# A change to a kernel

A Trainium2 kernel in Tile. Each change is traced through the code before it is run; then its result is given, and at the end why.

## The kernel

This version passes the check below. Lines that stand in the diff are not repeated here, as marked.

~~~python
# ... lines 1 to 3 stand in the diff
from concourse import mybir
from concourse.bass import ts
from concourse.masks import make_identity
from concourse._compat import with_exitstack
F32 = mybir.dt.float32
I32 = mybir.dt.int32
AF = mybir.ActivationFunctionType
# ... lines 11 to 16 stand in the diff
NH = 16
# ... lines 18 to 23 stand in the diff
    x, ctx_in, cond = a["x"], a["ctx_1024"], a["cond_1024"]
    B, N, _ = x.shape
    S = ctx_in.shape[1]
    NT = N // P
    MLP = a["L1_xcond_W_mlp1"].shape[1]
    MC = MLP // P
    const = ctx.enter_context(tc.tile_pool(name="const", bufs=1))
    xpool = ctx.enter_context(tc.tile_pool(name="xres", bufs=1))
    wpool = ctx.enter_context(tc.tile_pool(name="weights", bufs=5))
    rowp = ctx.enter_context(tc.tile_pool(name="rows", bufs=2))
    small = ctx.enter_context(tc.tile_pool(name="small", bufs=4))
    def load_w(name, u, rows=False, pool=wpool):
        t = pool.tile([P, KC, H], F32, tag="w", name=f"w_{name}_{u}")
        w = a[name]
        src = w[ts(u, H), :] if rows else w[:, ts(u, H)]
# ... lines 39 to 57 stand in the diff
        col_at[name] = n_cols
        n_cols += n
    bcol = const.tile([P, n_cols], F32, name="bcol")
    mod_q = const.tile([P, 8, B], F32, name="mod_q")
    mod_kv = const.tile([P, 8, B], F32, name="mod_kv")
    mod_l1 = const.tile([P, 24, B], F32, name="mod_l1")
    csT = const.tile([P, KC, B], F32, name="csT")
    gate_a = const.tile([B, H], F32, name="gate_a")
    gate_m = const.tile([B, H], F32, name="gate_m")
    def bias_cols(name, n=1, at=0):
        c = col_at[name] + at
        return bcol[:, c : c + n]
    def mod_unit(wname, bname, u, dst, psp, tag, gate=None, plus_one=False):
        w = load_w(wname, u)
        ps = psp.tile([P, H], F32, tag=tag, name=f"mod_ps_{wname}_{u}")
        if gate is not None:
            for k in range(KC):
                nc.tensor.matmul(
                    ps[:B, :], lhsT=csT[:, k, :], rhs=w[:, k, :],
                    start=(k == 0), stop=(k == KC - 1),
                )
            b_row = load_row(bname, u, "bv", parts=B)
            nc.vector.tensor_tensor(gate, ps[:B, :], b_row, ALU.add)
            return
        for j in range(KC):
            for k in range(KC):
                nc.tensor.matmul(
                    ps[:, j * B : (j + 1) * B], lhsT=w[:, k, ts(j, P)], rhs=csT[:, k, :],
                    start=(k == 0), stop=(k == KC - 1),
                )
        d = dst[:, KC * u : KC * (u + 1), :]
        nc.vector.tensor_tensor(
            d,
            ps[:, : KC * B].rearrange("p (j b) -> p j b", b=B),
            bias_cols(bname, KC, KC * u).unsqueeze(2).to_broadcast([P, KC, B]),
            ALU.add,
        )
        if plus_one:
            nc.vector.tensor_scalar(d, d, 1.0, None, ALU.add)
    xr = [None] * B
    with tc.tile_pool(name="setup", bufs=1) as sp, tc.tile_pool(
        name="setup_ps", bufs=2, space=PSUM
    ) as spp:
        c_sb = sp.tile([B, H], F32, name="c_sb")
        nc.sync.dma_start(out=c_sb, in_=cond)
        brow = sp.tile([n_cols, P], F32, name="brow")
        for name, n in col_names:
            at = col_at[name]
            nc.sync.dma_start(
                out=brow[at : at + n, :],
                in_=a[name][0 : n * P].rearrange("(c p) -> c p", p=P),
            )
        cs = sp.tile([B, H], F32, name="cs")
        nc.scalar.activation(cs, c_sb, AF.Silu)
# ... lines 112 to 117 stand in the diff
        nc.vector.tensor_copy(csT.rearrange("p k b -> p (k b)"), cp[:, : KC * B])
        mod_unit("L0_xcond_Wss_kv", "L0_xcond_bss_kv", 0, mod_kv, spp, "ps", plus_one=True)
        mod_unit("L0_xcond_Wss_kv", "L0_xcond_bss_kv", 1, mod_kv, spp, "ps")
        mod_unit("L0_xcond_Wss_q", "L0_xcond_bss_q", 0, mod_q, spp, "ps", plus_one=True)
        mod_unit("L0_xcond_Wss_q", "L0_xcond_bss_q", 1, mod_q, spp, "ps")
        for b in range(B):
            xr[b] = xpool.tile([P, NT, H], F32, name=f"x_{b}")
            nc.sync.dma_start(out=xr[b], in_=x[b].rearrange("(t p) d -> p t d", p=P))
            if b == 0:
                w_l0 = [load_w("L0_xcond_Wkv", 0), load_w("L0_xcond_Wkv", 1),
                        load_w("L0_xcond_Wq", 0), load_w("L0_xcond_Wp", 0)]
    def ln_stats(tiles, rows, eps, nm):
        n = len(tiles)
        mv = small.tile([P, NT, 2], F32, tag="mv", name=f"mv_{nm}")
        for i, t in enumerate(tiles):
            st = small.tile([P, 6], F32, tag="st", name=f"st_{nm}_{i}")
            nc.vector.bn_stats(st[:rows], t)
            nc.vector.bn_aggr(mv[:rows, i, :], st[:rows])
        v = small.tile([P, NT], F32, tag="ln_v", name=f"lnv_{nm}")
        y = small.tile([P, NT], F32, tag="ln_y", name=f"lny_{nm}")
        t = small.tile([P, NT], F32, tag="ln_t", name=f"lnt_{nm}")
        v, y, t = v[:rows, :n], y[:rows, :n], t[:rows, :n]
        nc.vector.tensor_scalar(v, mv[:rows, :n, 1], eps, None, ALU.add)
        nc.vector.tensor_scalar(
            y.bitcast(I32), v.bitcast(I32), -0.5, RSQRT_SEED, ALU.mult, ALU.add
        )
        nc.vector.tensor_scalar(v, v, -0.5, None, ALU.mult)
        for _ in range(4):
            nc.vector.tensor_tensor(t, y, y, ALU.mult)
            nc.vector.tensor_tensor(t, t, v, ALU.mult)
            nc.vector.scalar_tensor_tensor(y, t, 1.5, y, ALU.add, ALU.mult)
        return mv, y
    def normalise(dst, src, mv, y, i, rows):
# ... lines 151 to 163 stand in the diff
                nc.tensor.transpose(pt[:, ts(t, P)], xh[:, t, ts(k, P)], ident)
            o = pool.tile([P, N], F32, tag="xnT", bufs=bufs, name=f"xnT_{nm}{b}_{k}")
            if scale is None:
                nc.scalar.copy(o, pt)
            else:
                nc.scalar.activation(
# ... lines 170 to 186 stand in the diff
        if gate is not None:
            nc.gpsimd.tensor_tensor(tmp, tmp, gate, ALU.mult)
        nc.gpsimd.tensor_tensor(xr[b][:, t, :], xr[b][:, t, :], tmp, ALU.add)
    def gate_rows(gate, b, pool, psp, nm):
        ps = psp.tile([P, H], F32, tag="m", name=f"gate_ps_{nm}{b}")
        nc.tensor.matmul(ps, lhsT=sel[:, b, :], rhs=gate, start=True, stop=True)
# ... lines 193 to 281 stand in the diff
                    mx = small.tile([P, 2, NT], F32, tag="mx", name=f"mx_{nmf}_{i}")
                    nc.vector.tensor_reduce(mx, sv, AX.X, ALU.max)
                    p = work.tile([P, 2, NT, S], F32, tag="p", bufs=4, name=f"p_{nmf}_{i}")
                    nc.vector.tensor_tensor(
# ... lines 286 to 375 stand in the diff
                        sc[h // 2][:, h % 2, :],
                        lhsT=qT[ts(h, HD), ts(t, P)], rhs=kT[ts(h, HD), :],
                        start=True, stop=True,
                    )
                ps = []
# ... lines 381 to 410 stand in the diff
                            po[ts(h, HD), ts(t, P)],
                            lhsT=v[k][:, fc * P + h * HD : fc * P + (h + 1) * HD],
                            rhs=pTs[h // 2][:, h % 2, ts(k, P)],
# ... lines 414 to 453 stand in the diff
                dict(plus_one=False), dict(plus_one=True), dict(gate=gate_m),
# ... lines 455 to 471 stand in the diff
    with tc.tile_pool(name="mlp", bufs=2) as mlp, tc.tile_pool(
        name="mlp_w", bufs=MC // KC - 1
    ) as mlp_w, tc.tile_pool(
        name="ps_mlp", bufs=4, space=PSUM
    ) as ps_p:
        w_m2 += [
# ... lines 478 to 493 stand in the diff
                )
                hT.append(ht)
            g = gate_rows(gate_m, b, mlp, ps_p, "m")
            if b + 1 < B:
                xT = prelude(b + 1)
            for t in range(NT):
                py = ps_p.tile([P, H], F32, tag="m", name=f"y_ps_{b}_{t}")
                for j in range(MC):
                    nc.tensor.matmul(
                        py, lhsT=hT[j][:, ts(t, P)], rhs=w_m2[j // KC][:, j % KC, :],
                        start=(j == 0), stop=(j == MC - 1),
                    )
                add_residual(b, t, py, bo_row, g, mlp, "m")
                nc.sync.dma_start(out=out[b, ts(t, P), :], in_=xr[b][:, t, :])
_INS = [
    "x", "ctx_1024", "cond_1024",
    "L0_xcond_Wq", "L0_xcond_bq", "L0_xcond_Wkv", "L0_xcond_bkv", "L0_xcond_Wp", "L0_xcond_bp",
    "L0_xcond_Wss_q", "L0_xcond_bss_q", "L0_xcond_Wss_kv", "L0_xcond_bss_kv",
    "L1_xcond_W_mod", "L1_xcond_b_mod", "L1_xcond_W_qkv", "L1_xcond_b_qkv",
    "L1_xcond_W_proj", "L1_xcond_b_proj", "L1_xcond_W_qc", "L1_xcond_b_qc",
    "L1_xcond_W_kvc", "L1_xcond_b_kvc", "L1_xcond_W_cproj", "L1_xcond_b_cproj",
    "L1_xcond_W_mlp1", "L1_xcond_b_mlp1", "L1_xcond_W_mlp2", "L1_xcond_b_mlp2",
]
def kernel(**inputs):
    import numpy as _np
    import concourse.bacc as _bacc
    import concourse.tile as _tile
    from concourse import mybir as _mybir
    from concourse.bass_utils import run_bass_kernel_spmd as _run
    nc = _bacc.Bacc("TRN2", target_bir_lowering=False, num_devices=1)
    arrays, args = {}, {}
    for name in _INS:
        v = _np.ascontiguousarray(inputs[name])
        arrays[f"in_{name}_dram"] = v
        args[name] = nc.dram_tensor(
            f"in_{name}_dram", v.shape, _mybir.dt.from_np(v.dtype), kind="ExternalInput"
        ).ap()
    shape = arrays["in_x_dram"].shape
    out = nc.dram_tensor("out_0_dram", shape, _mybir.dt.float32, kind="ExternalOutput").ap()
    with _tile.TileContext(nc) as tc:
        tile_pixart_block(tc, args, out)
    r = _run(nc, [arrays], core_ids=[0])
    return r.results[0]["out_0_dram"]
~~~

## The check

Each version is built for the chip and then run in the instruction-level simulator with its race detector on. The run must end, and the outputs must be finite and agree with the reference within bounds. A version can fail by a data race, a semaphore race, a deadlock, NaN or inf, wrong values, a read of memory that it has not written, or a refusal by the build. The simulator fills memory that was never written with NaN and refuses most reads of bytes that still belong to an earlier tile. Tile gives a tile its slot at its first write; tiles of one tag take their slots in the order in which the code first writes them, while other ready work may be reordered; a deadlock over slots is found when the kernel is built.

## Change 1, to the kernel above

~~~diff
--- before.py
+++ after.py
@@ -1,3 +1,4 @@
+from collections import deque
 from contextlib import ExitStack
 import concourse.bass as bass
 import concourse.tile as tile
@@ -11,6 +12,7 @@
 ALU = mybir.AluOpType
 AX = mybir.AxisListType
 PSUM = bass.MemoryType.PSUM
+ENG = mybir.EngineType
 P = 128
 H = 512
 KC = H // P
@@ -18,6 +20,39 @@
 HD = H // NH
 SCALE = HD ** -0.5
 RSQRT_SEED = float(0x5F3759DF)
+class Filler:
+    def __init__(self):
+        self.q = deque()
+        self.done = set()
+        self.credit = 0.0
+    def add(self, key, gen):
+        self.q.append((key, gen))
+    def step(self):
+        while self.q:
+            key, gen = self.q[0]
+            try:
+                next(gen)
+                return True
+            except StopIteration:
+                self.done.add(key)
+                self.q.popleft()
+        return False
+    def pump(self, n):
+        self.credit += n
+        while self.credit >= 1.0:
+            self.credit -= 1.0
+            if not self.step():
+                self.credit = 0.0
+                return
+    def need(self, key):
+        while key not in self.done:
+            assert self.q, key
+            if not self.step():
+                break
+        assert key in self.done, key
+    def drain(self):
+        while self.step():
+            pass
 @with_exitstack
 def tile_pixart_block(ctx: ExitStack, tc: tile.TileContext, a: dict, out: bass.AP):
     nc = tc.nc
@@ -39,19 +74,17 @@
         nc.sync.dma_start(out=t, in_=src.rearrange("(k p) f -> p k f", p=P))
         return t
     def load_row(name, u, tag, parts=P):
-        t = rowp.tile([parts, H], F32, tag=tag, name=f"row_{name}_{u}")
+        t = rowp.tile([parts, H], F32, tag=tag, bufs=1 if tag == "bv" else 2, name=f"row_{name}_{u}")
         nc.sync.dma_start(out=t, in_=a[name][ts(u, H)].partition_broadcast(parts))
         return t
     ident = const.tile([P, P], F32, name="ident")
     make_identity(nc, ident)
     sel = const.tile([B, B, P], F32, name="sel")
     nc.vector.tensor_copy(sel, ident[:B, :B].unsqueeze(2).to_broadcast([B, B, P]))
-    sel4 = const.tile([4, 4, HD], F32, name="sel4")
-    nc.vector.tensor_copy(sel4, ident[:4, :4].unsqueeze(2).to_broadcast([4, 4, HD]))
     col_names = [
         ("L0_xcond_bss_q", 8), ("L0_xcond_bss_kv", 8), ("L1_xcond_b_mod", 24),
-        ("L0_xcond_bq", 4), ("L0_xcond_bkv", 4), ("L1_xcond_b_qkv", 8),
-        ("L1_xcond_b_qc", 4), ("L1_xcond_b_kvc", 4), ("L1_xcond_b_mlp1", MC),
+        ("L0_xcond_bq", 4), ("L0_xcond_bkv", 8), ("L1_xcond_b_qkv", 12),
+        ("L1_xcond_b_qc", 4), ("L1_xcond_b_kvc", 8), ("L1_xcond_b_mlp1", MC),
     ]
     col_at, n_cols = {}, 0
     for name, n in col_names:
@@ -112,6 +145,10 @@
         bp = spp.tile([P, H], F32, tag="ps", name="bcol_ps")
         nc.tensor.transpose(bp[:, :n_cols], brow, ident[:n_cols, :n_cols])
         nc.vector.tensor_copy(bcol, bp[:, :n_cols])
+        for name in ("L0_xcond_bq", "L1_xcond_b_qkv", "L1_xcond_b_qc"):
+            nc.vector.tensor_scalar(
+                bias_cols(name, KC), bias_cols(name, KC), SCALE, None, ALU.mult
+            )
         cp = spp.tile([P, H], F32, tag="ps", name="csT_ps")
         for k in range(KC):
             nc.tensor.transpose(cp[:, k * B : (k + 1) * B], cs[:, ts(k, P)], ident[:B, :B])
@@ -151,13 +188,12 @@
         nc.vector.tensor_scalar(
             dst, src, mv[:rows, i, 0:1], y[:, i : i + 1], ALU.subtract, ALU.mult
         )
-    def ln_T(b, eps, nm, pool, psp, scale=None, shift=None, bufs=6):
+    def ln_T(b, eps, nm, pool, psp, res, scale=None, shift=None, bufs=5):
         xb = xr[b]
         mv, y = ln_stats([xb[:, t, :] for t in range(NT)], P, eps, f"{nm}{b}")
         xh = pool.tile([P, NT, H], F32, tag="xh", bufs=1, name=f"xh_{nm}{b}")
         for t in range(NT):
             normalise(xh[:, t, :], xb[:, t, :], mv, y, t, P)
-        res = []
         for k in range(KC):
             pt = psp.tile([P, H], F32, tag="t", name=f"lnT_ps_{nm}{b}_{k}")
             for t in range(NT):
@@ -170,17 +206,22 @@
                     o, pt, AF.Identity, bias=shift[:, k, b : b + 1], scale=scale[:, k, b : b + 1]
                 )
             res.append(o)
-        return res
+            yield
     def mm_T(ps, w, j, xT):
         for k in range(KC):
             nc.tensor.matmul(
                 ps, lhsT=w[:, k, ts(j, P)], rhs=xT[k], start=(k == 0), stop=(k == KC - 1)
             )
+            yield
     def mm_N(ps, w, xT, cols):
         for k in range(KC):
             nc.tensor.matmul(
                 ps, lhsT=xT[k][:, cols], rhs=w[:, k, :], start=(k == 0), stop=(k == KC - 1)
             )
+            yield
+    def run(gen):
+        for _ in gen:
+            pass
     def add_residual(b, t, ps, b_row, gate, pool, nm):
         tmp = pool.tile([P, H], F32, tag="res", bufs=2, name=f"res_{nm}{b}_{t}")
         nc.vector.tensor_tensor(tmp, ps, b_row, ALU.add)
@@ -193,89 +234,85 @@
         g = pool.tile([P, H], F32, tag="gate", bufs=1, name=f"gate_{nm}{b}")
         nc.scalar.copy(g, ps)
         return g
-    with tc.tile_pool(name="work", bufs=2) as work, tc.tile_pool(
-        name="ps_s", bufs=2, space=PSUM
-    ) as ps_s, tc.tile_pool(name="ps_m", bufs=2, space=PSUM) as ps_m:
-        def finish_heads(o_ps, sums, nm):
-            rc = small.tile([P, NT, 4], F32, tag="rc", name=f"rc_{nm}")
-            nc.vector.reciprocal(rc, sums)
-            rt = ps_m.tile([P, H], F32, tag="t", name=f"rt_{nm}")
-            for t in range(NT):
-                nc.tensor.transpose(rt[:4, ts(t, P)], rc[:, t, :], ident)
-            rts = work.tile([4, H], F32, tag="rts", bufs=1, name=f"rts_{nm}")
-            nc.vector.tensor_copy(rts, rt[:4, :])
-            bc = ps_m.tile([P, H], F32, tag="m", name=f"bc_{nm}")
-            nc.tensor.matmul(
-                bc, lhsT=sel4.rearrange("k h d -> k (h d)"), rhs=rts, start=True, stop=True
-            )
-            o = work.tile([P, H], F32, tag="oT", bufs=5, name=f"oT_{nm}")
-            nc.scalar.copy(o, bc)
-            nc.vector.tensor_tensor(o, o_ps, o, ALU.mult)
-            return o
-        def cross_phase(nm, eps, w, names, modulated, between=None):
+    with tc.tile_pool(name="ps_s", bufs=2, space=PSUM) as ps_s, tc.tile_pool(
+        name="ps_m", bufs=2, space=PSUM
+    ) as ps_m:
+        def cross_phase(nm, eps, w, names, modulated, work, stack, between=None):
             w_k, w_v, w_q, w_o = w
-            bq, bkv, bv_row, bo_row = names
-            st = [None] * B
-            def prelude(b):
-                cx = work.tile([P, H], F32, tag="v", bufs=5, name=f"cx_{nm}{b}")[:S, :]
+            bq, bkv, bo_row = names
+            R = B * S
+            HB = R // 2
+            kT = work.tile([P, KC, R], F32, tag="ckT", bufs=1, name=f"ckT_{nm}")
+            vs = work.tile([S, B, H], F32, tag="cv", bufs=1, name=f"cv_{nm}")
+            prep = tc.alloc_tile_pool(name=f"prep_{nm}", bufs=2)
+            cT = prep.tile([P, KC, R], F32, tag="cT", bufs=1, name=f"cT_{nm}")
+            for b in range(B):
+                cx = prep.tile([S, H], F32, tag="cx", bufs=2, name=f"cx_{nm}{b}")
                 nc.sync.dma_start(out=cx, in_=ctx_in[b])
                 mv, y = ln_stats([cx], S, eps, f"c{nm}{b}")
                 normalise(cx, cx, mv, y, 0, S)
                 pt = ps_m.tile([P, H], F32, tag="t", name=f"cT_ps_{nm}{b}")
                 for k in range(KC):
                     nc.tensor.transpose(pt[:, ts(k, S)], cx[:, ts(k, P)], ident[:S, :S])
-                cT = work.tile([P, N], F32, tag="kT", bufs=3, name=f"cT_{nm}{b}")
-                cT = cT[:, : KC * S].rearrange("p (k s) -> p k s", s=S)
-                if modulated:
-                    for k in range(KC):
+                for k in range(KC):
+                    d = cT[:, k, ts(b, S)]
+                    if modulated:
                         nc.vector.tensor_scalar(
-                            cT[:, k, :], pt[:, ts(k, S)],
+                            d, pt[:, ts(k, S)],
                             mod_kv[:, k, b : b + 1], mod_kv[:, KC + k, b : b + 1],
                             ALU.mult, ALU.add,
                         )
-                else:
+                if not modulated:
                     nc.vector.tensor_copy(
-                        cT, pt[:, : KC * S].rearrange("p (k s) -> p k s", s=S)
-                    )
-                cTk = [cT[:, k, :] for k in range(KC)]
-                pk = ps_m.tile([P, H], F32, tag="m", name=f"kT_ps_{nm}{b}")
-                for j in range(KC):
-                    mm_T(pk[:, ts(j, S)], w_k, j, cTk)
-                kT = work.tile([P, N], F32, tag="kT", bufs=3, name=f"ckT_{nm}{b}")
-                kT = kT[:, : KC * S].rearrange("p (k s) -> p k s", s=S)
-                nc.vector.tensor_tensor(
-                    kT, pk[:, : KC * S].rearrange("p (k s) -> p k s", s=S),
-                    bias_cols(bkv, KC).unsqueeze(2).to_broadcast([P, KC, S]), ALU.add,
-                )
+                        cT[:, :, ts(b, S)], pt[:, : KC * S].rearrange("p (k s) -> p k s", s=S)
+                    )
                 pv = ps_m.tile([P, H], F32, tag="m", name=f"cv_ps_{nm}{b}")
-                mm_N(pv[:S, :], w_v, cTk, slice(0, S))
-                v = work.tile([P, H], F32, tag="v", bufs=5, name=f"cv_{nm}{b}")[:S, :]
-                nc.vector.tensor_tensor(v, pv[:S, :], bv_row[:S, :], ALU.add)
-                if modulated:
-                    xT = ln_T(b, eps, nm, work, ps_m, mod_q[:, 0:KC, :], mod_q[:, KC:, :])
-                else:
-                    xT = ln_T(b, eps, nm, work, ps_m)
-                st[b] = (kT, v, xT, [])
+                for k in range(KC):
+                    nc.tensor.matmul(
+                        pv[:S, :], lhsT=cT[:, k, ts(b, S)], rhs=w_v[:, k, :],
+                        start=(k == 0), stop=(k == KC - 1),
+                    )
+                nc.scalar.copy(vs[:, b, :], pv[:S, :])
+            for j in range(KC):
+                for g in range(2):
+                    pk = ps_m.tile([P, H], F32, tag="m", name=f"ckT_ps_{nm}{j}_{g}")
+                    for k in range(KC):
+                        nc.tensor.matmul(
+                            pk[:, :HB], lhsT=w_k[:, k, ts(j, P)], rhs=cT[:, k, ts(g, HB)],
+                            start=(k == 0), stop=(k == KC - 1),
+                        )
+                    nc.scalar.activation(
+                        kT[:, j, ts(g, HB)], pk[:, :HB], AF.Identity, bias=bias_cols(bkv, 1, j)
+                    )
+            prep.release()
+            work = stack.enter_context(tc.tile_pool(name=f"work_{nm}", bufs=2))
+            fill = Filler()
+            st = [dict(xT=[], q={}, o=[]) for _ in range(B)]
             def queries(b, fc):
                 pq = ps_m.tile([P, H], F32, tag="m", name=f"q_ps_{nm}{b}_{fc}")
-                mm_T(pq, w_q, fc, st[b][2])
+                yield from mm_T(pq, w_q, fc, st[b]["xT"])
                 qT = work.tile([P, N], F32, tag="qT", bufs=2, name=f"qT_{nm}{b}_{fc}")
-                nc.vector.tensor_scalar(
-                    qT, pq, bias_cols(bq, 1, fc), SCALE, ALU.add, ALU.mult
-                )
-                return qT
-            def scores(b, fc, qT):
+                nc.scalar.activation(
+                    qT, pq, AF.Identity, bias=bias_cols(bq, 1, fc), scale=SCALE
+                )
+                st[b]["q"][fc] = qT
+            def project(b, t):
+                pr = ps_m.tile([P, H], F32, tag="m", name=f"proj_ps_{nm}{b}_{t}")
+                yield from mm_N(pr, w_o, st[b]["o"], ts(t, P))
+                add_residual(b, t, pr, bo_row, None, work, nm)
+                if t == NT - 1 and between is not None:
+                    between(b)
+            def scores(b, fc):
                 nmf = f"{nm}{b}_{fc}"
-                kT = st[b][0]
+                qT = st[b]["q"].pop(fc)
                 sc = [ps_s.tile([P, 2, H], F32, tag="s", name=f"s_{nmf}_{i}") for i in range(2)]
                 for t in range(NT):
                     for h in range(4):
                         nc.tensor.matmul(
                             sc[h // 2][:, h % 2, ts(t, S)],
-                            lhsT=qT[ts(h, HD), ts(t, P)], rhs=kT[ts(h, HD), fc, :],
+                            lhsT=qT[ts(h, HD), ts(t, P)], rhs=kT[ts(h, HD), fc, ts(b, S)],
                             start=True, stop=True,
                         )
-                sums = small.tile([P, NT, 4], F32, tag="sums", name=f"sums_{nmf}")
                 ps = []
                 for i in range(2):
                     sv = sc[i][:, :, : NT * S].rearrange("p r (t s) -> p r t s", s=S)
@@ -286,90 +323,105 @@
                         p, sv, mx.unsqueeze(3).to_broadcast([P, 2, NT, S]), ALU.subtract
                     )
                     nc.scalar.activation(p, p, AF.Exp)
-                    nc.vector.tensor_reduce(
-                        sums[:, :, 2 * i : 2 * i + 2].rearrange("p t r -> p r t"),
-                        p, AX.X, ALU.add,
+                    sm = small.tile([P, 2, NT], F32, tag="sums", name=f"sm_{nmf}_{i}")
+                    nc.vector.tensor_reduce(sm, p, AX.X, ALU.add)
+                    nc.vector.reciprocal(sm, sm)
+                    nc.vector.tensor_tensor(
+                        p, p, sm.unsqueeze(3).to_broadcast([P, 2, NT, S]), ALU.mult
                     )
                     ps.append(p)
-                return ps, sums
-            def outputs(b, fc, ps, sums):
+                return ps
+            def outputs(b, fc, ps):
                 nmf = f"{nm}{b}_{fc}"
                 pTs = []
-                for i in range(2):
-                    pT = work.tile([P, 2, H], F32, tag="pT", bufs=2, name=f"pT_{nmf}_{i}")
-                    for r in range(2):
-                        pp = ps_m.tile([P, H], F32, tag="t", name=f"pT_ps_{nmf}_{i}_{r}")
-                        for t in range(NT):
-                            nc.tensor.transpose(pp[:S, ts(t, P)], ps[i][:, r, t, :], ident)
-                        nc.scalar.copy(pT[:S, r, :], pp[:S, :])
-                    pTs.append(pT)
+                for h in range(4):
+                    if h % 2 == 0:
+                        pTs.append(
+                            work.tile([S, 2, H], F32, tag="pT", bufs=2, name=f"pT_{nmf}_{h}")
+                        )
+                    pp = ps_m.tile([P, H], F32, tag="t", name=f"pT_ps_{nmf}_{h}")
+                    for t in range(NT):
+                        nc.tensor.transpose(pp[:S, ts(t, P)], ps[h // 2][:, h % 2, t, :], ident)
+                    nc.scalar.copy(pTs[-1][:, h % 2, :], pp[:S, :])
+                    fill.pump(1)
                 po = ps_m.tile([P, H], F32, tag="m", name=f"o_ps_{nmf}")
-                v = st[b][1]
                 for h in range(4):
                     nc.tensor.matmul(
                         po[ts(h, HD), :],
-                        lhsT=v[:, fc * P + h * HD : fc * P + (h + 1) * HD],
-                        rhs=pTs[h // 2][:S, h % 2, :],
+                        lhsT=vs[:, b, fc * P + h * HD : fc * P + (h + 1) * HD],
+                        rhs=pTs[h // 2][:, h % 2, :],
                         start=True, stop=True,
                     )
-                st[b][3].append(finish_heads(po, sums, nmf))
-            def tail(b):
-                for t in range(NT):
-                    pr = ps_m.tile([P, H], F32, tag="m", name=f"proj_ps_{nm}{b}_{t}")
-                    mm_N(pr, w_o, st[b][3], ts(t, P))
-                    add_residual(b, t, pr, bo_row, None, work, nm)
-                st[b] = None
-                if between is not None:
-                    between(b)
+                o = work.tile([P, H], F32, tag="oT", bufs=7, name=f"oT_{nmf}")
+                nc.vector.tensor_scalar(o, po, bias_cols(bkv, 1, KC + fc), None, ALU.add)
+                st[b]["o"].append(o)
+            def prelude(b):
+                if modulated:
+                    return ln_T(
+                        b, eps, nm, work, ps_m, st[b]["xT"], mod_q[:, 0:KC, :], mod_q[:, KC:, :]
+                    )
+                return ln_T(b, eps, nm, work, ps_m, st[b]["xT"])
             units = [(b, fc) for b in range(B) for fc in range(KC)]
-            prelude(0)
-            qT, before = queries(0, 0), None
+            run(prelude(0))
+            run(queries(0, 0))
+            fill.done.add(("q", 0, 0))
+            before = None
             for n, (b, fc) in enumerate(units):
-                now = (b, fc, *scores(b, fc, qT))
+                fill.need(("q", b, fc))
+                now = (b, fc, scores(b, fc))
                 if n + 1 < len(units):
-                    if fc == KC - 1:
-                        prelude(b + 1)
-                    qT = queries(*units[n + 1])
+                    fill.add(("q", *units[n + 1]), queries(*units[n + 1]))
+                if fc == 2 and b + 1 < B:
+                    fill.add(("ln", b + 1), prelude(b + 1))
                 if before is not None:
                     outputs(*before)
-                    if fc == 0:
-                        tail(b - 1)
+                if b > 0 and fc < 2:
+                    for t in (2 * fc, 2 * fc + 1):
+                        fill.add(("o", b - 1, t), project(b - 1, t))
+                fill.pump(5)
                 before = now
+            fill.drain()
             outputs(*before)
-            tail(B - 1)
-        def self_phase(w, bv_row, bo_row):
+            for t in range(NT):
+                run(project(B - 1, t))
+        def self_phase(w, bo_row, work):
             w_q, w_k, w_v, w_o = w
-            st = [None] * B
+            fill = Filler()
+            st = [dict(xT=[], v=[], o=[], qk={}) for _ in range(B)]
             def prelude(b):
-                xT = ln_T(
-                    b, 1e-6, "a", work, ps_m, mod_l1[:, KC : 2 * KC, :], mod_l1[:, 0:KC, :]
-                )
-                st[b] = (xT, [], [])
-            def values(b):
-                xT, v, _ = st[b]
-                for t in range(NT):
-                    pv = ps_m.tile([P, H], F32, tag="m", name=f"v_ps_{b}_{t}")
-                    mm_N(pv, w_v, xT, ts(t, P))
-                    vt = work.tile([P, H], F32, tag="v", bufs=5, name=f"v_{b}_{t}")
-                    nc.vector.tensor_tensor(vt, pv, bv_row, ALU.add)
-                    v.append(vt)
+                return ln_T(
+                    b, 1e-6, "a", work, ps_m, st[b]["xT"],
+                    mod_l1[:, KC : 2 * KC, :], mod_l1[:, 0:KC, :],
+                )
+            def values(b, t):
+                pv = ps_m.tile([P, H], F32, tag="m", name=f"v_ps_{b}_{t}")
+                yield from mm_N(pv, w_v, st[b]["xT"], ts(t, P))
+                vt = work.tile([P, H], F32, tag="v", bufs=8, name=f"v_{b}_{t}")
+                nc.scalar.copy(vt, pv)
+                st[b]["v"].append(vt)
             def queries_keys(b, fc):
-                xT = st[b][0]
                 pq = ps_m.tile([P, H], F32, tag="m", name=f"q_ps_a{b}_{fc}")
-                mm_T(pq, w_q, fc, xT)
+                yield from mm_T(pq, w_q, fc, st[b]["xT"])
                 qT = work.tile([P, N], F32, tag="qT", bufs=2, name=f"qT_a{b}_{fc}")
-                nc.vector.tensor_scalar(
-                    qT, pq, bias_cols("L1_xcond_b_qkv", 1, fc), SCALE, ALU.add, ALU.mult
+                nc.scalar.activation(
+                    qT, pq, AF.Identity, bias=bias_cols("L1_xcond_b_qkv", 1, fc), scale=SCALE
                 )
                 pk = ps_m.tile([P, H], F32, tag="m", name=f"k_ps_a{b}_{fc}")
-                mm_T(pk, w_k, fc, xT)
-                kT = work.tile([P, N], F32, tag="kT", bufs=3, name=f"kT_a{b}_{fc}")
-                nc.vector.tensor_scalar(
-                    kT, pk, bias_cols("L1_xcond_b_qkv", 1, KC + fc), None, ALU.add
-                )
-                return qT, kT
-            def scores(b, fc, t, qT, kT, sums):
+                yield from mm_T(pk, w_k, fc, st[b]["xT"])
+                kT = work.tile([P, N], F32, tag="kT", bufs=2, name=f"kT_a{b}_{fc}")
+                nc.scalar.activation(
+                    kT, pk, AF.Identity, bias=bias_cols("L1_xcond_b_qkv", 1, KC + fc)
+                )
+                st[b]["qk"][fc] = (qT, kT)
+            def project(b, t):
+                if t == 0:
+                    st[b]["g"] = gate_rows(gate_a, b, work, ps_m, "a")
+                pr = ps_m.tile([P, H], F32, tag="m", name=f"proj_ps_a{b}_{t}")
+                yield from mm_N(pr, w_o, st[b]["o"], ts(t, P))
+                add_residual(b, t, pr, bo_row, st[b]["g"], work, "a")
+            def scores(b, fc, t):
                 nmt = f"a{b}_{fc}_{t}"
+                qT, kT = st[b]["qk"][fc]
                 sc = [ps_s.tile([P, 2, H], F32, tag="s", name=f"s_{nmt}_{i}") for i in range(2)]
                 for h in range(4):
                     nc.tensor.matmul(
@@ -381,30 +433,37 @@
                 for i in range(2):
                     mx = small.tile([P, 2], F32, tag="nmx", name=f"nmx_{nmt}_{i}")
                     nc.vector.tensor_reduce(mx, sc[i], AX.X, ALU.max, negate=True)
+                    sm = small.tile([P, 2], F32, tag="sums", name=f"sm_{nmt}_{i}")
                     p = work.tile([P, 2, H], F32, tag="p", bufs=4, name=f"p_{nmt}_{i}")
                     for r in range(2):
-                        h = 2 * i + r
                         nc.scalar.activation(
                             p[:, r, :], sc[i][:, r, :], AF.Exp, bias=mx[:, r : r + 1],
-                            accum_out=sums[:, t, h : h + 1],
+                            accum_out=sm[:, r : r + 1],
+                        )
+                    nc.vector.reciprocal(sm, sm)
+                    for r in range(2):
+                        nc.vector.tensor_scalar(
+                            p[:, r, :], p[:, r, :], sm[:, r : r + 1], None, ALU.mult
                         )
                     ps.append(p)
                 return ps
-            def outputs(b, fc, t, ps, po, sums):
+            def outputs(b, fc, t, ps, po):
                 nmt = f"a{b}_{fc}_{t}"
-                v = st[b][1]
+                v = st[b]["v"]
                 pTs = []
-                for i in range(2):
-                    pT = work.tile([P, 2, H], F32, tag="pT", bufs=2, name=f"pT_{nmt}_{i}")
-                    for r in range(2):
-                        pp = ps_m.tile([P, H], F32, tag="t", name=f"pT_ps_{nmt}_{i}_{r}")
-                        for k in range(NT):
-                            nc.tensor.transpose(pp[:, ts(k, P)], ps[i][:, r, ts(k, P)], ident)
-                        if r == 0 and t % 2 == 0:
-                            nc.scalar.copy(pT[:, r, :], pp)
-                        else:
-                            nc.vector.tensor_copy(pT[:, r, :], pp)
-                    pTs.append(pT)
+                for h in range(4):
+                    if h % 2 == 0:
+                        pTs.append(
+                            work.tile([P, 2, H], F32, tag="pT", bufs=3, name=f"pT_{nmt}_{h}")
+                        )
+                    pp = ps_m.tile([P, H], F32, tag="t", name=f"pT_ps_{nmt}_{h}")
+                    for k in range(NT):
+                        nc.tensor.transpose(pp[:, ts(k, P)], ps[h // 2][:, h % 2, ts(k, P)], ident)
+                    if h % 2 == 0:
+                        nc.scalar.copy(pTs[-1][:, 0, :], pp)
+                    else:
+                        nc.vector.tensor_copy(pTs[-1][:, 1, :], pp)
+                    fill.pump(1.0625)
                 for k in range(NT):
                     for h in range(4):
                         nc.tensor.matmul(
@@ -414,40 +473,52 @@
                             start=(k == 0), stop=(k == NT - 1),
                         )
                 if t == NT - 1:
-                    st[b][2].append(finish_heads(po, sums, f"a{b}_{fc}"))
-            def tail(b):
-                g = gate_rows(gate_a, b, work, ps_m, "a")
-                for t in range(NT):
-                    pr = ps_m.tile([P, H], F32, tag="m", name=f"proj_ps_a{b}_{t}")
-                    mm_N(pr, w_o, st[b][2], ts(t, P))
-                    add_residual(b, t, pr, bo_row, g, work, "a")
-                st[b] = None
-            prelude(0)
-            nxt, before = queries_keys(0, 0), None
+                    o = work.tile([P, H], F32, tag="oT", bufs=5, name=f"oT_a{b}_{fc}")
+                    nc.vector.tensor_scalar(
+                        o, po, bias_cols("L1_xcond_b_qkv", 1, 2 * KC + fc), None, ALU.add
+                    )
+                    st[b]["o"].append(o)
+            def queue(b, fc):
+                if fc < KC - 1:
+                    fill.add(("qk", b, fc + 1), queries_keys(b, fc + 1))
+                    if fc == 2 and b + 1 < B:
+                        fill.add(("ln", b + 1), prelude(b + 1))
+                elif b + 1 < B:
+                    fill.add(("qk", b + 1, 0), queries_keys(b + 1, 0))
+                if fc < 2 and b > 0:
+                    for t in (2 * fc, 2 * fc + 1):
+                        fill.add(("o", b - 1, t), project(b - 1, t))
+                if fc == 2 and b + 1 < B:
+                    fill.add(("v", b + 1, 0), values(b + 1, 0))
+                if fc == 3 and b + 1 < B:
+                    for t in (1, 2, 3):
+                        fill.add(("v", b + 1, t), values(b + 1, t))
+            run(prelude(0))
+            run(queries_keys(0, 0))
+            for t in range(NT):
+                run(values(0, t))
+                fill.done.add(("v", 0, t))
+            fill.done.add(("qk", 0, 0))
+            before = None
             for b in range(B):
                 for fc in range(KC):
-                    qT, kT = nxt
-                    sums = small.tile([P, NT, 4], F32, tag="sums", name=f"sums_a{b}_{fc}")
+                    queue(b, fc)
                     po = None
                     for t in range(NT):
-                        ps = scores(b, fc, t, qT, kT, sums)
-                        if t == NT - 2:
-                            if fc + 1 < KC:
-                                nxt = queries_keys(b, fc + 1)
-                            elif b + 1 < B:
-                                prelude(b + 1)
-                                nxt = queries_keys(b + 1, 0)
+                        if t == 0:
+                            fill.need(("qk", b, fc))
+                        ps = scores(b, fc, t)
                         if before is not None:
+                            if before[:3] == (b, 0, 0):
+                                fill.need(("v", b, NT - 1))
                             outputs(*before)
-                        if fc == 0 and t == 0:
-                            values(b)
-                            if b > 0:
-                                tail(b - 1)
                         if t == 0:
                             po = ps_m.tile([P, H], F32, tag="m", name=f"o_ps_a{b}_{fc}")
-                        before = (b, fc, t, ps, po, sums)
+                        before = (b, fc, t, ps, po)
+            fill.drain()
             outputs(*before)
-            tail(B - 1)
+            for t in range(NT):
+                run(project(B - 1, t))
         def later_modulation(b):
             args = [
                 dict(plus_one=False), dict(plus_one=True), dict(gate=gate_a),
@@ -455,17 +526,21 @@
             ]
             if b < len(args):
                 mod_unit("L1_xcond_W_mod", "L1_xcond_b_mod", b, mod_l1, ps_m, "m", **args[b])
-        rows = load_row("L0_xcond_bkv", 1, "bv"), load_row("L0_xcond_bp", 0, "bo")
-        cross_phase(
-            "x", 1e-5, w_l0, ("L0_xcond_bq", "L0_xcond_bkv", *rows), True, later_modulation
-        )
-        w_l1 = [load_w("L1_xcond_W_qkv", u) for u in range(3)] + [load_w("L1_xcond_W_proj", 0)]
-        rows = load_row("L1_xcond_b_qkv", 2, "bv"), load_row("L1_xcond_b_proj", 0, "bo")
-        self_phase(w_l1, *rows)
-        w_c = [load_w("L1_xcond_W_kvc", 0), load_w("L1_xcond_W_kvc", 1),
-               load_w("L1_xcond_W_qc", 0), load_w("L1_xcond_W_cproj", 0)]
-        rows = load_row("L1_xcond_b_kvc", 1, "bv"), load_row("L1_xcond_b_cproj", 0, "bo")
-        cross_phase("c", 1e-6, w_c, ("L1_xcond_b_qc", "L1_xcond_b_kvc", *rows), False)
+        with tc.tile_pool(name="kv_x", bufs=1) as kv, ExitStack() as stack:
+            stack.enter_context(tc.manual_schedule(engines={ENG.PE}))
+            bo = load_row("L0_xcond_bp", 0, "bo")
+            names = ("L0_xcond_bq", "L0_xcond_bkv", bo)
+            cross_phase("x", 1e-5, w_l0, names, True, kv, stack, later_modulation)
+        with tc.tile_pool(name="work_a", bufs=2) as work, tc.manual_schedule(engines={ENG.PE}):
+            w_l1 = [load_w("L1_xcond_W_qkv", u) for u in range(3)] + [load_w("L1_xcond_W_proj", 0)]
+            self_phase(w_l1, load_row("L1_xcond_b_proj", 0, "bo"), work)
+        with tc.tile_pool(name="kv_c", bufs=1) as kv, ExitStack() as stack:
+            stack.enter_context(tc.manual_schedule(engines={ENG.PE}))
+            w_c = [load_w("L1_xcond_W_kvc", 0), load_w("L1_xcond_W_kvc", 1),
+                   load_w("L1_xcond_W_qc", 0), load_w("L1_xcond_W_cproj", 0)]
+            bo = load_row("L1_xcond_b_cproj", 0, "bo")
+            names = ("L1_xcond_b_qc", "L1_xcond_b_kvc", bo)
+            cross_phase("c", 1e-6, w_c, names, False, kv, stack)
         w_m1 = [load_w("L1_xcond_W_mlp1", u) for u in range(MC // KC)]
     w_m2 = [load_w("L1_xcond_W_mlp2", 0, rows=True)]
     bo_row = load_row("L1_xcond_b_mlp2", 0, "bo")
@@ -478,16 +553,18 @@
             load_w("L1_xcond_W_mlp2", u, rows=True, pool=mlp_w) for u in range(1, MC // KC)
         ]
         def prelude(b):
-            return ln_T(
-                b, 1e-6, "m", mlp, ps_p,
+            res = []
+            run(ln_T(
+                b, 1e-6, "m", mlp, ps_p, res,
                 mod_l1[:, 4 * KC : 5 * KC, :], mod_l1[:, 3 * KC : 4 * KC, :], bufs=4,
-            )
+            ))
+            return res
         xT = prelude(0)
         for b in range(B):
             hT = []
             for j in range(MC):
                 ph = ps_p.tile([P, H], F32, tag="m", name=f"h_ps_{b}_{j}")
-                mm_T(ph, w_m1[j // KC], j % KC, xT)
+                run(mm_T(ph, w_m1[j // KC], j % KC, xT))
                 ht = mlp.tile([P, N], F32, tag="hT", bufs=MC + 1, name=f"hT_{b}_{j}")
                 nc.scalar.activation(
                     ht, ph, AF.Gelu_apprx_tanh, bias=bias_cols("L1_xcond_b_mlp1", 1, j)
~~~

### Trace

1. Hunks in order.
 - `Filler`: FIFO of generators with credit, `need`, `drain`.
 - `load_row`: tag "bv" drops to one slot; `sel4` goes.
 - `col_names`: kv biases 8 columns, qkv 12.
 - Setup: q bias columns multiplied in place by SCALE.
 - `ln_T`, `mm_T`, `mm_N` become generators; xnT has 5 slots.
 - `finish_heads` goes. `cross_phase` computes K and V for all batches in a `prep` pool, then opens its own work pool.
 - `self_phase`: v 8 slots, kT 2, pT 3, probabilities normalised before the transpose, projections queued as fill.
 - Callers: three pools, PE under `manual_schedule`. The MLP runs generators whole.

2. Columns. With MC=16 (four mlp1 units), n_cols = 8+8+24+4+8+12+4+8+16 = 92. `brow` [92,128] and `ident[:n_cols, :n_cols]` stay below 128. Names and offsets come from `col_at`, so every reader moves along with its table entry.

3. Is the q bias scaled twice or not at all? The old form was (pq+b)·SCALE. Now `bias_cols(name, KC)` is multiplied once, for the first four columns only, and `AF.Identity` gets `scale=SCALE`. The Trainium skill's ScalarE page gives func(scale·in+bias), so the result is SCALE·pq + SCALE·b. Keys read columns KC+fc of qkv, or the separate bkv, both unscaled.

4. Is the v bias lost? V is copied without it. Rows of p are divided by their own sum before the transpose, so each row sums to 1 and adding the bias to the output is equal. `bias_cols(bkv, 1, KC + fc)` and `2 * KC + fc` are features fc·128+p; po holds v columns `fc * P + h * HD` on partitions `ts(h, HD)`. Same feature on each partition. Removing the reciprocal broadcast is therefore sound.

5. Normalisation operands: `sm` [P,2] is written by two `accum_out` columns, inverted, then read as the [P,1] scalar. In the cross phase it is [P,2,NT], broadcast over S. All bytes have a writer. Each reads at most one PSUM tensor.

6. Cross preparation: `cT[:, k, ts(b, S)]` is filled for every b, then `ts(g, HB)` with HB=R//2 covers R when R is even. `later_modulation(b)` has six entries and must fill all of them, so B is at least 6; 8 is assumed for sums below. Then HB=4S, at most 512 where KC·S fits a bank: one bank. vs [S,B,H] and pT [S,2,H] share partitions 0..S-1 as matmul operands.

7. PSUM space: "s" is 2 slots of 2 banks, "t" 2, "m" 2: eight banks, as many as exist.

8. SBUF in self_phase with B=8, bytes per partition. const: 512+4096+384+256+256+768+128+4096 = 10496; xr 65536; weights 40960; rows 2048+4096 = 6144; small, eight tags of four 32-byte slots, 1024. Sum 124160. Work: xh 8192, xnT 10240, v 16384, qT 4096, kT 4096, p 16384, pT 12288, oT 10240, res 4096, gate 2048 = 88064. Total 212224 against about 208 KiB: about 600 bytes remain. The passing form by the same sum took 211008. It fits, narrowly, if nothing else is reserved.

9. SBUF in cross: 124160 + kT 128S + vs 16384 + xh 8192 + xnT 10240 + qT 4096 + p 128S + pT 8192 + oT 14336 + res 4096 = 189696+256S. S=64 gives 206080, S=77 gives 209408. S is not printed; above about 90 it would not fit. `prep` (cT 128S plus 4096) is released before `work` opens, and the pools close in reverse order.

10. Self fill, run by hand. Work per fc: fc0 qk 8 + two projections 8 = 16; fc1 16; fc2 qk 8 + ln 4 + v 4 = 16; fc3 qk 8 + v 12 = 20. Pump gives 16·1.0625 = 17 per fc. For b=0, fc3 ends with 3 steps left, all of v(1,3). At (1,0,0), `outputs(0,3,3)` pumps 4: the three v steps, then one of qk(1,1), which also finalises v. `need(("v", b, NT - 1))` at t=1 is met. Backlogs after fc0, fc1, fc2 are 2, 1, 0.

11. Can project(0,0) start before st[0]["o"] has four tiles? It sits behind qk(1,1)'s 8 steps, and only 4 are pumped before `outputs(0,3,3)` appends the fourth. No.

12. oT has 5 slots. o(1,0) takes the fifth. o(1,1) needs one from batch 0, last read by project(0,3). Its one remaining matmul is the first pumped step of `outputs(1,1,3)`, ahead of the write. No cycle even with PE order fixed.

13. "m" has two slots. In self, po holds one from its first matmul to t=3; one generator at a time holds the other. The old po is evacuated at the end of `outputs(b,fc,3)`, before the new po's first matmul in the next `outputs`. gate_rows' tile is copied out before pr takes its slot. Within qk, pq is evacuated before pk.

14. Other slots. xnT: ln(b+1) stands behind qk(b,3), last reader of batch b. v: 4+4 of 8. qT, kT: tile fc+1 replaces fc-1, whose scores are earlier on PE. p: two pairs. pT: three slots, readers earlier. None waits on later PE work.

15. Cross fill: 9 steps per unit; work 12, 12, 8, 4, total 36. Backlogs are 3, 6, 5; at (b,3) `need` takes two steps, finishing q(b,3) and starting ln(b+1). q(b+1,0) queues behind ln. Projections are added only after `outputs(b-1,3)`. o(b,1) comes while project(b-1,3) is half done: at most six live, seven slots. Scores pop qT before the next query is queued.

16. Modulation inside project: `between(b)` comes after `add_residual`, so pr can leave. Weights: w_k and w_v are finished after prep, so load_w finds a slot. The one "bv" slot serves two gates far apart. Units 0 to 5 end before self_phase reads mod_l1.

17. Accumulation: interleaved generators write their own banks; po groups for t finish before t+1 begins. The skill's zero-region rule for a shared bank is kept.

18. Generators: `res.append(o)` precedes each yield, and every call passes `res` in position. `work` is rebound before the closures use it. The MLP prelude returns a full list. What `manual_schedule` and `alloc_tile_pool` do beyond PE order is not printed; the Trainium skill does not say.

19. Weighing: no fault found. The riskiest new access is the oT reuse by o(1,1) under fixed PE order, closed by `fill.pump(1.0625)` standing before the po matmuls. The remaining doubts are the margin of about 600 bytes and the unprinted S. A pass is forecast.

Verdict before the run: it passes the check (chance of passing: 80 in 100).

### Result

The version passed the check.

## Why change 1 passed

A near version deadlocked:

~~~text
DeadlockException: Deadlock detected!
Tile row_L1_xcond_b_mod_5_3582 (needed by I-3583, InstDMACopy from kernel.py::78) is waiting for a slot of tag 'bv' of pool 'rows' (bufs=1); all of that tag's slots are held by row_L1_xcond_b_mod_2_2331.
Tile row_L1_xcond_b_cproj_0_13998 (needed by I-13999, InstDMACopy from kernel.py::78) is waiting for a slot of tag 'bo' of pool 'rows' (bufs=2); all of that tag's slots are held by row_L0_xcond_bp_0_235, row_L1_xcond_b_proj_0_3933.
[cut]
~~~

From that version to this one:

~~~diff
--- before.py
+++ after.py
@@ -353,5 +353,5 @@
                         start=True, stop=True,
                     )
-                o = work.tile([P, H], F32, tag="oT", bufs=5, name=f"oT_{nmf}")
+                o = work.tile([P, H], F32, tag="oT", bufs=7, name=f"oT_{nmf}")
                 nc.vector.tensor_scalar(o, po, bias_cols(bkv, 1, KC + fc), None, ALU.add)
                 st[b]["o"].append(o)
@@ -376,7 +376,8 @@
                 if before is not None:
                     outputs(*before)
-                if b > 0:
-                    fill.add(("o", b - 1, fc), project(b - 1, fc))
-                fill.pump(4)
+                if b > 0 and fc < 2:
+                    for t in (2 * fc, 2 * fc + 1):
+                        fill.add(("o", b - 1, t), project(b - 1, t))
+                fill.pump(5)
                 before = now
             fill.drain()
~~~

The weak place is the "oT" ring in `cross_phase`. With PE order fixed, a new output tile must get its slot without waiting for a projection that stands behind blocked PE work; that rule follows from the code and the settled slot order.

Here projections 0 and 1 are queued at fc 0, and 2 and 3 at fc 1. Nine pumped steps per unit leave project(0,3) two matmuls short when o(1,1) is written. That makes four live tiles in `bufs=7`, since o(0,0) and o(0,1) have had their last read; before o(1,2) the projection has finished.

The near version queued one projection per fc, pumped eight steps, and had `bufs=5`. There o(1,0) took the fifth slot, and o(1,1) had to wait for project(0,3), queued only at (1,3), behind q(2,0). po(1,1) and po(1,2) then held both "m" slots, q(2,0) could get none, and project(0,3) stood behind it on PE.

The printed waits are likely downstream. The `mod_2` row keeps the 'bv' slot because its reader needs blocked matmuls, so `mod_5` waits; the 'bo' rows wait alike. The uncut lines do not name the "oT" pair. The single 'bv' slot is unchanged in the passing version. Either edit alone was not run.

On a chip. No chip run of this version is shown, and a pass in the simulator leaves that open.

The trace in hindsight. The forecast was right. Step 15 decided it: backlogs 3, 6, 5 recount exactly, "six live, seven slots" holds only as an upper bound (four are live at o(1,1), since project(0,3) has read o(0,0) and o(0,1) for the last time), and it covers the ring whose near version hung. The byte sums of steps 8 and 9 also recount. Step 19 ranked the self-phase ring as riskiest, whereas the near run points to the cross-phase one, already closed in step 15. The values B=8, MC=16 and S were assumptions; `mod_5` in the message supports B of at least 6. The pass settles that the build accepts the space and the unprinted `manual_schedule` and `alloc_tile_pool` as used; it leaves S itself unknown.

To carry over. When deferred work is interleaved under a fixed PE order, count for each ring the tiles still awaiting queued readers at every new first write, and check that no such reader stands behind PE work needing a PSUM slot that the waiting writer must free.
